# A change to a kernel

A Trainium2 kernel in Tile. Each change is traced through the code before it is run; then its result is given, and at the end why.

## The inputs

From the reference program:

~~~python
kernel_name = 'mk_adaln_d1_jaxref_r4_076eb0'
~~~

The reference program's inputs, by name, type and shape:

~~~text
L0_attn_hidden_states: float32 [2, 1024, 1024]
L0_attn_Wqkv: float32 [3072, 1024]
L0_attn_q_ln_w: float32 [1024]
L0_attn_q_ln_b: float32 [1024]
L0_attn_k_ln_w: float32 [1024]
L0_attn_k_ln_b: float32 [1024]
L0_attn_Wout: float32 [1024, 1024]
L0_ffn_Wg: float32 [2752, 1024]
L0_ffn_Wu: float32 [2752, 1024]
L0_ffn_Wd: float32 [1024, 2752]
L0_ffn_ag: float32 [2752]
L0_ffn_au: float32 [2752]
L0_ffn_ad: float32 [1024]
L0_c: float32 [2, 1024]
L0_wmod: float32 [1024, 6144]
~~~

## The kernel

This version passes the check below. Parts that the changes do not touch are left out, as marked.

~~~python
import itertools
from contextlib import ExitStack
import numpy as np
import concourse.bass as bass
import concourse.tile as tile
from concourse import mybir
from concourse.bass import ds, ts
from concourse.masks import make_identity
from concourse._compat import with_exitstack
FP = mybir.dt.float32
AF = mybir.ActivationFunctionType
ALU = mybir.AluOpType
PSUM = bass.MemoryType.PSUM
DRAM = bass.MemoryType.DRAM
P = 128
H = 32
HD = 32
# ... lines 18 to 50 left out
):
    nc = tc.nc
    B, S, D = x.shape
    INTER = wg_t.shape[1]
    KC = D // P
# ... lines 56 to 58 left out
    HALF = D // 2
    const = ctx.enter_context(tc.tile_pool(name="const", bufs=1))
    dram = ctx.enter_context(tc.tile_pool(name="dram", bufs=1, space=DRAM))
    x1_dram = [
        dram.tile([P, D], FP, tag=f"x1_{t}", name=f"x1_{t}") for t in range(B * NT)
    ]
    ident = const.tile([P, P], FP, name="ident")
    make_identity(nc, ident)
    ones = const.tile([P, P], FP, name="ones")
# ... lines 68 to 81 left out
        r0 = (h % 4) * HD
        nc.gpsimd.memset(qfac[r0 : r0 + HD, h // 4 : h // 4 + 1], -SCALE / SLOPES[h])
    R_QW = B * KC
    R_QB, R_KW, R_KB, R_AD = R_QW + KC, R_QW + 2 * KC, R_QW + 3 * KC, R_QW + 4 * KC
    R_AG = R_AD + KC
    R_AU = R_AG + NIC
    NR = R_AU + NIC
    vt = const.tile([P, NR], FP, name="vt")
    modt = const.tile([P, NMOD, KC, B], FP, name="modt")
    with tc.tile_pool(name="prep", bufs=1) as prep, tc.tile_pool(
        name="wmod", bufs=4
    ) as wmp, tc.tile_pool(name="prep_ps", bufs=6, space=PSUM) as pps, tc.tile_pool(
        name="prep_tp", bufs=1, space=PSUM
    ) as ptp:
        rows = prep.tile([P, P], FP, name="rows")
# ... lines 97 to 121 left out
        mrow = prep.tile([B, NMOD * D], FP, name="mrow")
# ... lines 123 to 145 left out
            sgn = prep.tile([P, KC, B], FP, tag="sgn", name=f"sgn{m}")
            nc.vector.tensor_scalar(sgn, modt[:, m], 0.0, 2.0, ALU.is_ge, ALU.mult)
            nc.vector.tensor_scalar_add(sgn, sgn, -1.0)
            mag = prep.tile([P, KC, B], FP, tag="mag", name=f"mag{m}")
# ... lines 150 to 154 left out
    def spread(dst, m, b, small, psum_tile):
        for k in range(KC):
            dg = small.tile([P, P], FP, tag="dg", name=f"dg_{m}_{b}_{k}")
            nc.vector.tensor_scalar_mul(dg, ident, modt[:, m, k, b : b + 1])
            nc.tensor.matmul(psum_tile[:, ts(k, P)], ones, dg, start=True, stop=True)
        nc.vector.tensor_copy(dst, psum_tile)
# ... lines 161 to 182 left out
    with tc.tile_pool(name="qkv", bufs=1) as qkvp:
        for b in range(B):
# ... lines 185 to 187 left out
            with tc.tile_pool(name="hT", bufs=1) as hp, tc.tile_pool(
                name="wq", bufs=12
            ) as wqp, tc.tile_pool(name="xin", bufs=2) as xp, tc.tile_pool(
                name="raw", bufs=2
            ) as rawp, tc.tile_pool(name="qsmall", bufs=4) as sm, tc.tile_pool(
                name="mm_ps", bufs=2, space=PSUM
            ) as mmp, tc.tile_pool(name="tp_ps", bufs=4, space=PSUM) as tpp:
# ... lines 195 to 207 left out
                def turn(part, t, raw):
                    dst, r_w, r_b = ((qT, R_QW, R_QB), (kT, R_KW, R_KB))[part]
                    transpose_affine(
                        lambda k: dst[:, k, ts(t, P)],
                        raw,
                        lambda k: vt[:, r_w + k : r_w + k + 1],
                        lambda k: vt[:, r_b + k : r_b + k + 1],
                        tpp,
                        f"qk{b}_{part}_{t}",
                    )
# ... lines 218 to 243 left out
            with tc.tile_pool(name="wo", bufs=1) as wop, tc.tile_pool(
                name="att", bufs=3
            ) as ap_, tc.tile_pool(name="tok", bufs=2) as tkp, tc.tile_pool(
                name="asmall", bufs=4
            ) as sm, tc.tile_pool(name="sc_ps", bufs=2, space=PSUM) as scp, tc.tile_pool(
                name="pt_ps", bufs=2, space=PSUM
            ) as ptp, tc.tile_pool(name="av_ps", bufs=2, space=PSUM) as avp:
# ... lines 251 to 258 left out
                        ao = tkp.tile([P, D], FP, tag="ao", name=f"ao_{b}_{qt}")
                        sums = sm.tile([P, H], FP, tag="sums", name=f"sums_{b}_{qt}")
# ... lines 261 to 351 left out
    with tc.tile_pool(name="ffn", bufs=1) as fp, tc.tile_pool(name="fsmall", bufs=3) as sm:
        x2 = [fp.tile([P, D], FP, tag=f"x2_{t}", name=f"x2_{t}") for t in range(B * NT)]
        h2T = [fp.tile([P, KC, 512], FP, tag=f"h2T_{g}", name=f"h2T_{g}") for g in range(B * S // 512)]
        gb = [fp.tile([P, D], FP, tag=f"gb{b}", name=f"gb{b}") for b in range(B)]
        with tc.tile_pool(name="xn", bufs=2) as xp, tc.tile_pool(
            name="tp2_ps", bufs=4, space=PSUM
        ) as tpp, tc.tile_pool(name="gb_ps", bufs=1, space=PSUM) as gbp:
            for b in range(B):
                gps = gbp.tile([P, D], FP, tag="gps", name=f"gbps_{b}")
# ... lines 361 to 374 left out
        with tc.tile_pool(name="wgu", bufs=2) as wp, tc.tile_pool(
            name="wd", bufs=2
        ) as wdp, tc.tile_pool(name="act", bufs=3) as acp, tc.tile_pool(
            name="gu_ps", bufs=2, space=PSUM
        ) as gup, tc.tile_pool(name="dn_ps", bufs=4, space=PSUM) as dnp:
# ... lines 380 to 390 left out
            pending = None
            for i in range(NIC):
# ... lines 393 to 408 left out
                for tb in range(B * S // 512):
# ... lines 410 to 428 left out
                    pending = (i, n, tb, act, wds[tb * 512 // S])
# ... lines 430 to 450 left out
):
    nc = tc.nc
    B, S, D = x.shape
    INTER = wg_t.shape[1]
    KC = D // P
    NT = S // P
    NIC = (INTER + P - 1) // P
    NMOD = wmod.shape[1] // D
    HALF = D // 2
    QB = 512
# ... lines 461 to 463 left out
    const = work.enter_context(tc.tile_pool(name="const", bufs=1))
    dram = ctx.enter_context(tc.tile_pool(name="dram", bufs=1, space=DRAM))
    x1_dram = [
        dram.tile([P, D], FP, tag=f"x1_{t}", name=f"x1_{t}") for t in range(B * NT)
    ]
    hop_dram = [
        [dram.tile([P, 7, KC // 2, P], FP, tag=f"hop_{b}_{j}", name=f"hop_{b}_{j}") for j in range(NT // 2)]
        for b in range(B)
    ]
    qk_dram = [
        [dram.tile([P, KC, S], FP, tag=f"qk_{b}_{r}", name=f"qk_{b}_{r}") for r in range(2)]
        for b in range(B)
    ]
    v_dram = [dram.tile([P, NT, D], FP, tag=f"v_{b}", name=f"v_{b}") for b in range(B)]
    ao_dram = [
        [dram.tile([P, KC, QB], FP, tag=f"ao_{b}_{qb}", name=f"ao_{b}_{qb}") for qb in range(S // QB)]
        for b in range(B)
    ]
    wt_dram = [
        dram.tile([P, 4, KC // 2, HALF], FP, tag=f"wt_{r}", name=f"wt_{r}") for r in range(4)
    ]
    sum_dram, rec_dram = (
        [
            [dram.tile([H, QB], FP, tag=f"{n}_{b}_{qb}", name=f"{n}_{b}_{qb}") for qb in range(S // QB)]
            for b in range(B)
# ... lines 489 to 494 stand in the diff
    NJ = NT // 2
    h2_dram = [
        [dram.tile([P, KC, 2, P], FP, tag=f"h2_{b}_{j}", name=f"h2_{b}_{j}") for j in range(NJ)]
        for b in range(B)
    ]
    bop_dram = {
        o: dram.tile([P, 7, NJ, 2, P], FP, tag=f"bop_{o}", name=f"bop_{o}") for o in OUTER
    }
    wd_dram = {
        o: dram.tile([P, NSB, 2, HALF], FP, tag=f"wdop_{o}", name=f"wdop_{o}")
        for o in ("T1", "T2", "T3", "T4")
    }
    AOUT = ("A11", "A12", "S2", "S1", "S3", "S4", "A22")
    act_dram = {
        q: dram.tile([P, NSB, 2, 2, HALF], FP, tag=f"act_{q}", name=f"act_{q}") for q in AOUT
    }
    rest_dram = [
        dram.tile([P, B, NJ, 2, P], FP, tag=f"actr_{r}", name=f"actr_{r}") for r in range(2)
    ]
    ident = const.tile([P, P], FP, name="ident")
    make_identity(nc, ident)
    ones = const.tile([P, P], FP, name="ones")
# ... lines 517 to 520 left out
    with tc.tile_pool(name="kwp", bufs=1) as kwp:
        for span, e, h0, h1 in ((128, 7, 0, 4), (256, 6, 4, 8), (QB, 4, 8, H)):
# ... lines 523 to 534 left out
    R_QW = B * KC
    R_QB, R_KW, R_KB, R_AD = R_QW + KC, R_QW + 2 * KC, R_QW + 3 * KC, R_QW + 4 * KC
    R_AG = R_AD + KC
    R_AU = R_AG + NIC
    NR = R_AU + NIC
    vt = const.tile([P, NR], FP, name="vt")
    modt = const.tile([P, NMOD, KC, B], FP, name="modt")
    MC = 32
    sc = const.tile([P, KC, MC], FP, name="sc")
    nc.gpsimd.memset(sc, 0.0)
    GC = 4 * 512
    def mod_product(ps, wm, k, n0):
        for n in range(2):
            tc.keep_in_program_order(
                nc.tensor.matmul(
                    ps[ts(n0 + n, MC), :], sc[:, k, :], wm[:, ts(n, 512)],
# ... lines 551 to 557 stand in the diff
            nc.tensor.transpose(psum_tile[:, r, :], mrow[:, ts(r, P)], ident)
        nc.vector.tensor_copy(
            modt[:, 2 * g : 2 * g + 2].rearrange("p m (h r) b -> p (m h) r b", r=4),
            psum_tile.rearrange("p r (n c) -> p n r c", c=MC)[:, :, :, 0:B],
        )
# ... lines 563 to 580 stand in the diff
        tc.keep_in_program_order(eng.dma_start(wm, wmod[ts(k, P), ds(g * GC + n0 * 512, 1024)]))
        return wm
    early = ctx.enter_context(ExitStack())
    qpools = [
        early.enter_context(tc.tile_pool(name=n, bufs=k))
        for n, k in (("a", 2), ("w", 1), ("raw", 4), ("part", 1), ("qs", 1), ("xin", 2), ("qsmall", 2))
    ]
    with tc.tile_pool(name="prep", bufs=1) as prep, tc.tile_pool(
        name="wmod", bufs=2 * KC
    ) as wmp, tc.tile_pool(name="prep_ps", bufs=1, space=PSUM) as pps:
# ... lines 591 to 609 left out
        rows = prep.tile([P, P], FP, name="rows")
        nc.vector.memset(rows, 0.0)
        for r, v in ((R_QW, q_ln_w), (R_QB, q_ln_b), (R_KW, k_ln_w), (R_KB, k_ln_b), (R_AD, ad)):
            nc.scalar.dma_start(rows[r : r + KC, :], v.rearrange("(k p) -> k p", p=P))
        full = INTER // P
        rest = INTER - full * P
        for r, v, at in ((R_AG, ag, 0), (R_AU, au, 64)):
            nc.scalar.dma_start(
                rows[r : r + full, :], v[0 : full * P].rearrange("(k p) -> k p", p=P)
            )
            if rest:
                nc.scalar.dma_start(
                    rows[r + full : r + full + 1, at : at + rest], v[full * P : INTER].rearrange("(o p) -> o p", o=1)
                )
        vps = pps.tile([P, P], FP, name="vps")
# ... lines 625 to 638 stand in the diff
        for m, t in enumerate(tiles):
            st = small.tile([P, 2, 6], FP, tag=f"st{m}", name=f"st_{nm}_{m}")
            for j in range(2):
                nc.vector.bn_stats(st[:, j, :], t[:, ts(j, HALF)])
            nc.vector.bn_aggr(mv[:, m, :], st)
        ve = small.tile([P, n], FP, tag="ve", name=f"ve_{nm}")
        nc.vector.tensor_scalar_add(ve, mv[:, :, 1], EPS)
        lv = small.tile([P, n], FP, tag="lv", name=f"lv_{nm}")
        nc.scalar.activation(lv, mv[:, :, 1], AF.Ln, bias=eps_t)
        rstd = small.tile([P, n], FP, tag="rstd", name=f"rstd_{nm}")
        nc.scalar.activation(rstd, lv, AF.Exp, scale=-0.5)
        fix = small.tile([P, n], FP, tag="fix", name=f"fix_{nm}")
# ... lines 651 to 659 left out
    TURN = 0.6
# ... lines 661 to 663 left out
    def matmul(*args, **kw_):
        return in_order(nc.tensor.matmul(*args, **kw_))
    def transpose(*args, **kw_):
        return in_order(nc.tensor.transpose(*args, **kw_))
    class Banks:
# ... lines 669 to 677 left out
        def turn(self):
            self.seen = self.made
            self.nt = (self.nt + 1) % len(self.others)
            return self.others[self.nt]
    SEVEN = (
        ("x", "A11", "B11", "P1"), ("y", "A12", "B21", "P2"), ("x", "S2", "T2", "U2"),
        ("y", "S1", "T1", "P5"), ("x", "S3", "T3", "U3"), ("y", "S4", "B22", "P53"),
        ("x", "A22", "T4", "U6"),
# ... lines 686 to 688 left out
    SLOT = {q: i for i, q in enumerate(("A11", "A12", "S3", "A22", "S1", "S2", "S4"))}
    def sums_a(a, e0, e1):
        v = {q: a[:, i] for q, i in SLOT.items()}
        e0.tensor_add(v["S1"], v["S3"], v["A22"])
# ... lines 693 to 705 stand in the diff
        if not made:
            nc.gpsimd.tensor_sub(bt["T1"], bt["T3"], bt["B11"])
# ... lines 708 to 716 stand in the diff
        for c_, qa, qb_, q in SEVEN:
            bank = x if c_ == "x" else y
            first = q in ("P1", "P2", "P5")
            for j in range(KC // 2):
                matmul(
                    bank, a(qa, j), bt[qb_][:, j, :],
# ... lines 723 to 729 stand in the diff
            yield from between(q)
    def turned(tile_, t_bank, dst, mul, add, g, shared=True):
        tp = t_bank.rearrange("p (j c) -> p j c", j=4)
        for j in range(4):
            transpose(tp[:, j, :], tile_[:, ts(4 * g + j, P)], ident)
        for j in range(4):
            k = 4 * g + j
            if j % 2 == 0 or not shared:
                nc.vector.tensor_scalar(dst(k), tp[:, j, :], mul(k), add(k), ALU.mult, ALU.add)
            else:
                nc.scalar.activation(dst(k), tp[:, j, :], AF.Identity, scale=mul(k), bias=add(k))
    def column(t, r):
        return lambda k: t[:, r + k : r + k + 1]
    class Todo:
# ... lines 744 to 747 left out
        def run(self, n, all_=False):
            for _ in range(min(n, len(self.list))):
                if not all_ and not self.banks.fresh():
                    return
                self.list.pop(0)(self.banks.turn())
                yield TURN
        def places(self, q0, n):
            order = [q for _, _, _, q in SEVEN]
            def between(q):
                if order.index(q) >= q0:
                    yield from self.run(n)
            return between
    def tokens(b, j, todo, ap_, xp, sm):
# ... lines 761 to 767 left out
        for m in range(2):
            for g in range(2):
                def go(bank, m=m, g=g):
                    q = (("A11", "A12"), ("S3", "A22"))[m][g]
                    turned(
                        xs[m], bank, lambda k: a[:, SLOT[q], k % 4, :],
                        lambda k: modt[:, 1, k, b : b + 1], lambda k: modt[:, 0, k, b : b + 1], g,
                    )
                    if (m, g) == (1, 1):
                        sums_a(a, nc.vector, nc.gpsimd)
                        nc.sync.dma_start(hop_dram[b][j], a)
# ... lines 779 to 781 left out
    def projections(b, pools, banks, places, extra=None):
        ap_, wp_, rawp, partp, qsp, xp, sm = pools
        todo = Todo(banks)
        made = {}
        if b == 0:
            made[0] = tokens(b, 0, todo, ap_, xp, sm)
        for part in range(3):
            bt = weights_b(wp_, wqkv_t[:, ts(part, D)], f"{b}_{part}", wt_dram[part], b > 0)
            for j in range(NT // 2):
# ... lines 791 to 807 left out
                def read(q, bank):
# ... lines 809 to 813 left out
                    dst = raws[m][:, ts(n, HALF)]
# ... lines 815 to 832 left out
                for m in range(2):
                    for g in range(2):
                        def go(bank, m=m, g=g, raws=raws, qs=qs, r_w=r_w, r_b=r_b, part=part, j=j):
                            turned(
                                raws[m], bank, lambda k: qs[:, k, m, :], column(vt, r_w), column(vt, r_b), g, b == 0
                            )
                            if (m, g) == (1, 1):
                                nc.sync.dma_start(
                                    qk_dram[b][part][:, :, ds(2 * j * P, 2 * P)],
                                    qs.rearrange("p k m t -> p k (m t)"),
                                )
# ... lines 844 to 857 left out
    def attention(pools, adders, banks):
# ... lines 859 to 874 left out
        def scores(b, qb, k, jb):
            qc, kc, _ = chunks[b, qb, k]
            y0 = max(qb * QB, jb * P)
# ... lines 878 to 882 left out
            for half in (1, 0):
# ... lines 884 to 888 left out
                for g in range(2):
                    r0 = (2 * half + g) * HD
# ... lines 891 to 915 left out
        def weigh(b, qb, k, jb, ps):
            y0 = max(qb * QB, jb * P)
# ... lines 918 to 929 left out
            if jb == last:
                ao = rsp.tile([P, QB], FP, tag="ao", name=f"aot_{b}_{k}_{qb}")
                nc.scalar.copy(ao, acc[0])
                nc.sync.dma_start(ao_dram[b][qb][:, k, :], ao)
            if jb:
                for half in range(2):
                    dst = acc[1][half][:, :, ds(off, n)]
                    adders[b](half, jb).tensor_add(dst, dst, ps[half][:, :, 0:n])
        def settle(b, qb, k, ps):
            sm = banks.turn()
# ... lines 940 to 962 left out
        for i, u in enumerate(UNITS + [None] * (LAG + 2)):
# ... lines 964 to 969 left out
            if i >= LAG and queue:
                b, qb, k, jb, ps = queue.pop(0)
# ... lines 972 to 991 left out
        for _ in dense:
            pass
    def alone(dense):
        for _ in dense:
            pass
# ... lines 997 to 1008 left out
    def down_weights(i, pool):
# ... lines 1010 to 1014 left out
        B11, B12, B21, B22 = (w[:, 2 * kh : 2 * kh + 2, n] for kh, n in ((0, 0), (0, 1), (1, 0), (1, 1)))
# ... lines 1016 to 1022 left out
    def out_weights(i, pool):
        w = pool.tile([P, 5, HALF], FP, tag="wos", name=f"wos_{i}")
        for kh in range(2):
            nc.sync.dma_start(w[:, 2 * kh : 2 * kh + 2], wout_t[ds((kh * 4 + i) * P, P), :].rearrange("p (n e) -> p n e", n=2))
# ... lines 1027 to 1031 left out
            nc.sync.dma_start(wt_dram[3][:, r, i], w[:, at])
    def down_operand(o, l, c):
        if o in wd_dram:
            return wd_dram[o][:, :, l, ts(c, 256)]
# ... lines 1036 to 1083 stand in the diff
                nc.sync.dma_start(xr, x[b, ts(qts[m], P), :])
                xs.append(xr)
            part_t = {}
            def read(q, bank):
                if q in ("P1", "U2", "P5"):
                    part_t[q] = partp.tile([P, 512], FP, tag=q, name=f"o{q}_{b}_{j}")
                    nc.scalar.copy(part_t[q], bank)
                    return
                m, n = QUAD[q]
                yg = partp.tile([P, 512], FP, tag=f"yg{n}", name=f"yg_{q}_{b}_{j}")
                if q == "U6":
                    nc.vector.tensor_mul(yg, ga[:, ts(n, HALF)], bank)
                else:
# ... lines 1097 to 1103 stand in the diff
            xn = []
            for m in range(2):
                t_ = tkp.tile([P, D], FP, tag="xn", name=f"xn_{b}_{qts[m]}", bufs=2)
                xn.append(t_)
            normalize(xs, xn, sm, f"f{b}_{j}")
            h2 = keep(b, j)
            for m in range(2):
                for g in range(2):
                    def go(bank, m=m, g=g, xn=xn, h2=h2, j=j):
                        turned(
                            xn[m], bank, lambda k: h2[:, k, m, :],
                            lambda k: modt[:, 4, k, b : b + 1], lambda k: modt[:, 3, k, b : b + 1], g, False,
                        )
                        if (m, g) == (1, 1):
                            nc.sync.dma_start(h2_dram[b][j], h2)
                            if b == 0:
# ... lines 1120 to 1131 stand in the diff
        nc.vector.tensor_sub(t1, lo1, t1)
        nc.vector.tensor_sub(t2, hi1, t1)
        nc.gpsimd.tensor_sub(t3, hi1, lo1)
        nc.gpsimd.tensor_sub(t4, t4, t2)
        for o, v, eng in (
            ("T2", t2, nc.vector), ("T1", t1, nc.vector), ("T3", t3, nc.gpsimd),
            ("B22", hi1, nc.vector), ("T4", t4, nc.gpsimd),
# ... lines 1139 to 1145 stand in the diff
        return nc.gpsimd if half and jb % 2 else nc.vector
    def rest_weights(pool):
        w = [pool.tile([P, KC, P], FP, name=f"restw{r}") for r in range(3)]
        (r0, n0), (r1, n1) = REST
        nc.gpsimd.memset(w[2], 0.0)
        for dst, src_, r, n in (
            (w[0], wg_t, r0, n0), (w[1], wu_t, r0, n0),
            (w[2][:, :, 0:n1], wg_t, r1, n1), (w[2][:, :, 64 : 64 + n1], wu_t, r1, n1),
# ... lines 1154 to 1169 stand in the diff
                for k in range(KC):
                    matmul(bank, rest_w[r][:, k, :], hl[:, k, :], start=(k == 0), stop=(k == KC - 1))
                ps.append(bank)
                yield 3.4
            sg = pool.tile([P, 2, 256], FP, tag="rsg", name=f"rsg_{b}_{j}")
            ac = pool.tile([P, 2, 256], FP, tag="rac", name=f"rac_{b}_{j}")
            nc.scalar.activation(sg[:, 0], ps[0], AF.Silu, scale=vt[:, R_AG + ib : R_AG + ib + 1])
            nc.scalar.activation(
                sg[64 : 64 + n1, 1], ps[2][0:n1], AF.Silu, scale=vt[0:n1, R_AG + ib + 1 : R_AG + ib + 2]
            )
            nc.vector.scalar_tensor_tensor(
                ac[:, 0], ps[1], vt[:, R_AU + ib : R_AU + ib + 1], sg[:, 0], ALU.mult, ALU.mult
            )
            nc.vector.scalar_tensor_tensor(
                ac[64 : 64 + n1, 1], ps[2][64 : 64 + n1],
                vt[64 : 64 + n1, R_AU + ib + 1 : R_AU + ib + 2], sg[64 : 64 + n1, 1], ALU.mult, ALU.mult,
            )
            nc.sync.dma_start(rest_dram[0][:, b, j], ac[:, 0].rearrange("p (h t) -> p h t", h=2))
            nc.sync.dma_start(
                rest_dram[1][0:n1, b, j], ac[64 : 64 + n1, 1].rearrange("p (h t) -> p h t", h=2)
            )
    def in_range(pool, psp):
# ... lines 1192 to 1196 left out
        lows = psp.tile([P, 512], FP, tag="rp", name="lows")[0:1, 0:P]
        transpose(lows, low, ident)
# ... lines 1199 to 1204 left out
    bankp = late_pools.enter_context(tc.tile_pool(name="bank", bufs=1, space=PSUM, side="right"))
    three = [bankp.tile([P, 512], FP, tag=f"bank{i}", name=f"bank{i}") for i in range(3)]
    with ExitStack() as st:
        five = st.enter_context(tc.tile_pool(name="five", bufs=1, space=PSUM))
        wmr = st.enter_context(tc.tile_pool(name="wmr", bufs=4))
# ... lines 1210 to 1215 stand in the diff
        pieces = [(g, k, n0) for k in range(KC) for g in sums for n0 in (0, 2)]
        AHEAD = 3
        loaded = [mod_load(wmr, nc.sync, *pieces[i]) for i in range(AHEAD)]
        left = list(range(len(pieces)))
        def late(todo, n):
            for i in left[:n]:
                def go(bank, i=i):
                    g, k, n0 = pieces[i]
                    if i + AHEAD < len(pieces):
                        loaded.append(mod_load(wmr, nc.sync, *pieces[i + AHEAD]))
                    mod_product(sums[g], loaded.pop(0), k, n0)
                todo.add(go)
            del left[:n]
        def extra(todo, n):
            if n in (1, 2, 5, 6):
                out_weights((1, 2, 5, 6).index(n), wosp)
            if n in (5, 7, 8, 9):
# ... lines 1233 to 1243 stand in the diff
            if us == "mark":
                break
        banks.others = banks.others[0:1]
        banks.nt = 0
    att = ctx.enter_context(ExitStack())
    apools = [
        att.enter_context(tc.tile_pool(name=n, bufs=k, side="right"))
        for n, k in (("chunk", 2), ("prob", 6), ("rs", 1))
    ] + [
        att.enter_context(tc.tile_pool(name=n, bufs=k, space=PSUM))
# ... lines 1254 to 1257 left out
    kept = {}
    right = {}
    def keep(b, j):
        pool, tag = (right["rest"], f"kept{j % 2}") if b == 1 and j >= NJ - 2 else (right["hb"], "h2")
        kept[b, j] = pool.tile([P, KC, 2, P], FP, tag=tag, name=f"h2t_{b}_{j}")
        return kept[b, j]
    out_args = []
    def dense_work():
        yield from dense0
        yield from projections(1, qpools, banks, 1)
        early.close()
        hbp = right["hb"] = ost.enter_context(tc.tile_pool(name="hb", bufs=1))
        wop = ost.enter_context(tc.tile_pool(name="wo", bufs=1))
        opools = [
            ost.enter_context(tc.tile_pool(name=n, bufs=k))
# ... lines 1273 to 1281 stand in the diff
    ]
# ... lines 1283 to 1307 stand in the diff
    STAGES = (
        ("A11", "B11", None, "X"), ("A12", "B21", "X", "C"), ("S2", "T2", "X", "X"),
        ("S1", "T1", None, "Z"), ("S3", "T3", "X", "X"), ("S4", "B22", "T", "T"),
        ("A22", "T4", "X", "X"),
    )
    CHAIN = tuple((c_, qa, qb_, q) for c_, qa, qb_, q in SEVEN)
    def merge(q, bank, to, frm, part_t, pool, nm):
        if q in ("P1", "U2", "P5"):
            m, n = {"P1": (0, 0), "U2": (0, 1), "P5": (1, 1)}[q]
            part_t[q] = pool.tile(list(bank.shape), FP, tag=f"{nm[0]}{q}", name=f"{nm}_{q}")
            if frm is None:
                nc.scalar.copy(part_t[q], bank)
# ... lines 1320 to 1329 left out
    with ExitStack() as ff:
        ffp = [ff.enter_context(tc.tile_pool(name="ff_b", bufs=4, space=PSUM, side="right"))]
        turns = [0]
        def ffbank(nm):
            turns[0] += 1
            return ffp[(turns[0] - 1) // 4 % 2].tile([P, 512], FP, tag="ff", name=nm)
        with ExitStack() as gu:
            def open_(name, bufs=1):
                return gu.enter_context(tc.tile_pool(name=name, bufs=bufs))
# ... lines 1339 to 1343 left out
                        W[mat][q] = (wlp if q == "A22" else wap if q[0] == "A" else wbp).tile(
                            [P, 4, 2, P], FP, tag=f"{mat}{q}", name=f"w{mat}{q}_{s}"
                        )
# ... lines 1347 to 1358 left out
                    nc.gpsimd.tensor_add(o["S1"], o["S3"], o["A22"])
                    nc.gpsimd.tensor_sub(o["S2"], o["S1"], o["A11"])
                    nc.gpsimd.tensor_sub(o["S3"], o["A11"], o["S3"])
                    nc.gpsimd.tensor_sub(o["S4"], o["A12"], o["S2"])
            def gate_inner(W, s, n_):
                ins = {}
                for mat in ("g", "u"):
                    v = W[mat][STAGES[n_][0]].rearrange("p (q c) l f -> p q c l f", q=2)
                    a11, a12, a21, a22 = v[:, 0, :, 0], v[:, 1, :, 0], v[:, 0, :, 1], v[:, 1, :, 1]
                    si = wip.tile([P, 4, 2, P], FP, tag=f"si{mat}", name=f"si{mat}_{s}_{n_}")
                    nc.gpsimd.tensor_add(si[:, 0], a21, a22)
                    nc.gpsimd.tensor_sub(si[:, 1], si[:, 0], a11)
                    nc.gpsimd.tensor_sub(si[:, 2], a11, a21)
                    nc.gpsimd.tensor_sub(si[:, 3], a12, si[:, 1])
                    ins[mat] = dict(
                        A11=a11, A12=a12, A22=a22, S1=si[:, 0], S2=si[:, 1], S3=si[:, 2], S4=si[:, 3]
                    )
                return ins
            def moving(s, n_, i):
                qb_ = CHAIN[i][2]
                bt = bsp.tile([P, NJ, 2, P], FP, tag="bt", name=f"bt_{s}_{n_}_{i}")
                nc.sync.dma_start(bt, bop_dram[STAGES[n_][1]][:, INNER.index(qb_)])
                return bt
# ... lines 1382 to 1397 stand in the diff
                gate_sums(W)
                res = {}
                def result(mat, x_):
                    if (mat, x_) not in res:
                        res[mat, x_] = {"X": rxp, "C": rcp}.get(x_, rzp).tile(
                            [P, 2, 2, 512], FP, tag=f"{mat}{x_}", name=f"{mat}{x_}_{s}",
                            bufs=2 if (mat, x_) == ("u", "X") else None,
                        )
                    return res[mat, x_]
                def final(x_, m, q):
                    g, u = res["g", x_], res["u", x_]
# ... lines 1409 to 1414 left out
                    if q != "A21":
                        nc.sync.dma_start(act_dram[q][:, s], u)
                for n_, (oa, ob, frm, to) in enumerate(STAGES):
# ... lines 1418 to 1420 left out
                    bank = {
                        (mat, c_): ffbank(f"{mat}{c_}_{s}_{n_}")
                        for mat in ("g", "u")
                        for c_ in ("x", "y")
                    }
                    part = {"g": {}, "u": {}}
                    tiles = {
                        mat: (None if frm is None else result(mat, frm), result(mat, to)) for mat in ("g", "u")
# ... lines 1429 to 1434 stand in the diff
                                nc.tensor.matmul(
                                    ps.rearrange("p (j t) -> p j t", j=NJ), ins[mat][qa][:, c2, :], bt[:, :, c2, :],
                                    start=(q in ("P1", "P2", "P5") and c2 == 0), stop=(c2 == 1),
                                    skip_group_check=True,
                                )
                            f_, t_ = tiles[mat]
                            merge(
                                q, ps, lambda m, n: t_[:, m, n, :],
                                None if f_ is None else (lambda m, n: f_[:, m, n, :]),
# ... lines 1444 to 1453 left out
                    elif oa == "S3":
                        for mat in ("g", "u"):
                            nc.gpsimd.tensor_add(res[mat, "Z"], res[mat, "X"], res[mat, "Z"])
                        final("Z", 1, "A22")
                    elif oa == "S4":
                        final("T", 0, "A21")
                    elif oa == "A22":
                        final("X", 1, "A12")
                a11, a12, a21, a22 = (res["u", x_] for x_ in ("C", "X", "T", "Z"))
                for l in range(2):
# ... lines 1464 to 1482 stand in the diff
            ra = [dlp.tile([P, B, NJ, 2, P], FP, name=f"ra{r}") for r in range(2)]
            rw = [dlp.tile([P, D], FP, name=f"rw{r}") for r in range(2)]
            for b in range(B):
                gb.append(dlp.tile([P, D], FP, name=f"gb{b}"))
            res = {}
            def finish(x_, b, n, i):
                c_ = res[x_, i]
                for th in range(2):
                    ps = ffbank(f"dr_{x_}_{i}_{th}")
                    for r, (_, rows_) in enumerate(REST):
                        nc.tensor.matmul(
                            ps, ra[r][0:rows_, b, i, th, :], rw[r][0:rows_, ts(n, HALF)],
# ... lines 1495 to 1502 left out
            for n_, (oa, ob, frm, to) in enumerate(STAGES):
# ... lines 1504 to 1509 left out
                nc.vector.tensor_sub(wt["T1"], wt["B12"], wt["B11"])
                nc.vector.tensor_sub(wt["T2"], wt["B22"], wt["T1"])
                nc.gpsimd.tensor_sub(wt["T3"], wt["B22"], wt["B12"])
                nc.gpsimd.tensor_sub(wt["T4"], wt["B21"], wt["T2"])
                for i in range(NJ):
# ... lines 1515 to 1519 left out
                    a11, a12, a21, a22 = v[:, :, 0, 0], v[:, :, 1, 0], v[:, :, 0, 1], v[:, :, 1, 1]
# ... lines 1521 to 1526 left out
                    bank = {
# ... lines 1528 to 1533 left out
                    for c_, qa, qb_, q in CHAIN:
                        for s in range(NSB):
                            nc.tensor.matmul(
                                bank[c_], ins[qa][:, s, :], wt[qb_][:, s, :],
# ... lines 1538 to 1540 left out
                        merge(
                            q, bank[c_], lambda m, n: t_[:, m, ts(n, 256)],
                            None if f_ is None else (lambda m, n: f_[:, m, ts(n, 256)]),
                            part, dpp, f"d_{n_}_{i}",
                        )
                    if oa == "A12":
                        if i == 0:
                            for r, (r0, rows_) in enumerate(REST):
# ... lines 1549 to 1557 stand in the diff
                        nc.gpsimd.tensor_add(res["T", i], res["X", i], res["Z", i])
                    elif oa == "S3":
                        nc.gpsimd.tensor_add(res["Z", i], res["X", i], res["Z", i])
                        finish("Z", 1, 1, i)
                    elif oa == "S4":
                        finish("T", 0, 1, i)
                    elif oa == "A22":
# ... lines 1565 to 1589 left out
def kernel(**inputs):
# ... lines 1591 to 1594 left out
    for name, transposed in _INS:
# ... lines 1596 to 1598 left out
        args.append(
            nc.dram_tensor(
# ... lines 1601 to 1604 left out
    args.append(nc.dram_tensor("out_0_dram", shape, FP, kind="ExternalOutput").ap())
# ... lines 1606 to 1609 left out
~~~

## The check

Each version is built for the chip and then run in the instruction-level simulator with its race detector on. The run must end, and the outputs must be finite and agree with the reference within bounds. A version can fail by a data race, a semaphore race, a deadlock, NaN or inf, wrong values, a read of memory that it has not written, or a refusal by the build. The simulator fills memory that was never written with NaN and refuses most reads of bytes that still belong to an earlier tile. Tile gives a tile its slot at its first write; tiles of one tag take their slots in the order in which the code first writes them, while other ready work may be reordered; a deadlock over slots is found when the kernel is built. The race detector takes semaphore waits and drains, with what follows from them, as order. Queue order serves between TensorE's matmuls and transposes, except in the row-tile case below; on another engine it does not order a compute instruction's write after an earlier compute instruction's read, whatever the distance. It also counts as data races, when nothing orders them, two engines on one PSUM bank and 32-partition quadrant, reads included; two matmuls from different row tiles of one tiling mode into one bank and quadrant; and two Pool instructions in which different Q7 cores both read or both write the same 16 partitions, the cores being counted from each operand's start partition. A wait on an engine's compute instruction covers its earlier compute instructions. Most reads of SBUF or PSUM bytes last written under another tensor's name are refused, padding included.

## Change 1, to the kernel above

~~~diff
--- before.py
+++ after.py
@@ -489,6 +489,7 @@
         ]
         for n in ("sum", "rec")
     )
+    gate_dram = {m: dram.tile([B, D], FP, tag=f"gate_{m}", name=f"gate_{m}") for m in (2, 5)}
     NSB = INTER // (4 * P)
     REST = [(r, min(P, INTER - r)) for r in range(NSB * 4 * P, INTER, P)]
     assert len(REST) == 2 and REST[0][1] == P and REST[1][1] <= 64 and B == 2
@@ -551,7 +552,7 @@
                     start=(k == 0), stop=(k == KC - 1),
                 )
             )
-    def mod_vectors(g, ps, pool, psum_tile):
+    def mod_vectors(g, ps, pool, psum_tile, adrow=None):
         mrow = pool.tile([P, 512], FP, tag="mrow", name=f"mrow_{g}")
         nc.vector.tensor_copy(mrow, ps)
         for r in range(4):
@@ -563,18 +564,20 @@
         for m in (2 * g, 2 * g + 1):
             if m in (1, 4):
                 nc.vector.tensor_scalar_add(modt[:, m], modt[:, m], 1.0)
-            if m in (2, 5):
-                sgn = pool.tile([P, KC, B], FP, tag="sgn", name=f"sgn{m}")
-                nc.vector.tensor_scalar(sgn, modt[:, m], 0.0, 2.0, ALU.is_ge, ALU.mult)
+            if m in gate_dram:
+                r0 = (m - 2 * g) * 2 * MC
+                row = mrow[r0 : r0 + 2 * MC, :]
+                sgn = pool.tile([P, 512], FP, tag="sgn", name=f"sgn{m}")[r0 : r0 + 2 * MC, :]
+                nc.vector.tensor_scalar(sgn, row, 0.0, 2.0, ALU.is_ge, ALU.mult)
                 nc.vector.tensor_scalar_add(sgn, sgn, -1.0)
-                mag = pool.tile([P, KC, B], FP, tag="mag", name=f"mag{m}")
-                nc.vector.tensor_mul(mag, sgn, modt[:, m])
-                nc.vector.tensor_scalar_max(mag, mag, 0.25)
-                nc.vector.tensor_mul(modt[:, m], sgn, mag)
-            if m == 5:
-                for b in range(B):
-                    nc.vector.tensor_mul(
-                        modt[:, 5, :, b], modt[:, 5, :, b], vt[:, R_AD : R_AD + KC]
+                nc.vector.tensor_mul(row, sgn, row)
+                nc.vector.tensor_scalar_max(row, row, 0.25)
+                nc.vector.tensor_mul(row, sgn, row)
+                if m == 5:
+                    nc.vector.tensor_mul(row, row, adrow[r0 : r0 + 2 * MC, :])
+                for n in range(2):
+                    nc.sync.dma_start(
+                        gate_dram[m][:, ts(n, 512)], mrow[r0 + n * MC : r0 + n * MC + B, :]
                     )
     def mod_load(pool, eng, g, k, n0):
         wm = pool.tile([P, 1024], FP, tag="wm", name=f"wm_{g}_{k}_{n0}")
@@ -625,14 +628,6 @@
         nc.tensor.transpose(vps, rows, ident)
         nc.vector.tensor_copy(vt, vps[:, 0:NR])
         nc.vector.tensor_scalar_mul(vt[:, R_QW : R_QB + KC], vt[:, R_QW : R_QB + KC], SCALE)
-    def spread(dst, m, b, small, psum_tile, ks=None):
-        for j, k in enumerate(range(KC) if ks is None else ks):
-            dg = small.tile([P, P], FP, tag="dg", name=f"dg_{m}_{b}_{k}")
-            nc.vector.tensor_scalar_mul(dg, ident, modt[:, m, k, b : b + 1])
-            tc.keep_in_program_order(
-                nc.tensor.matmul(psum_tile[:, ts(j, P)], ones, dg, start=True, stop=True)
-            )
-        nc.vector.tensor_copy(dst, psum_tile)
     def normalize(tiles, outs, small, nm):
         n = len(tiles)
         mv = small.tile([P, n, 2], FP, tag="mv", name=f"mv_{nm}")
@@ -693,13 +688,18 @@
         e0.tensor_sub(v["S2"], v["S1"], v["A11"])
         e1.tensor_sub(v["S3"], v["A11"], v["S3"])
         e1.tensor_sub(v["S4"], v["A12"], v["S2"])
-    def weights_b(pool, w, nm, sums=None, made=False):
+    def weights_b(pool, w, nm, sums, made):
         bt = {
             q: pool.tile([P, KC // 2, HALF], FP, tag=f"w{q}", name=f"w{q}_{nm}")
             for q in ("B11", "B21", "T3", "B22", "T1", "T2", "T4")
         }
-        for q, kh, n in (("B11", 0, 0), ("B21", 1, 0), ("T3", 0, 1), ("B22", 1, 1)):
-            if q != "T3" or not made:
+        blocks = {"B11": (0, 0), "B21": (1, 0), "T3": (0, 1), "B22": (1, 1)}
+        parts = {"T4": 0, "T1": 1, "T2": 2, "T3": 3}
+        for q in ("B11", "B21", "T2", "T1", "T3", "B22", "T4") if made else blocks:
+            if made and q in parts:
+                nc.sync.dma_start(bt[q], sums[:, parts[q]])
+            else:
+                kh, n = blocks[q]
                 nc.sync.dma_start(
                     bt[q], w[ds(kh * D // 2, D // 2), ds(n * HALF, HALF)].rearrange("(k p) f -> p k f", p=P)
                 )
@@ -708,9 +708,9 @@
             nc.vector.tensor_sub(bt["T2"], bt["B22"], bt["T1"])
             nc.gpsimd.tensor_sub(bt["T3"], bt["B22"], bt["T3"])
             nc.gpsimd.tensor_sub(bt["T4"], bt["B21"], bt["T2"])
-        if sums is not None:
-            for r, q in ((2, "T2"), (1, "T1"), (3, "T3"), (0, "T4")):
-                nc.sync.dma_start(*((bt[q], sums[:, r]) if made else (sums[:, r], bt[q])))
+        if not made:
+            for q in ("T2", "T1", "T3", "T4"):
+                nc.sync.dma_start(sums[:, parts[q]], bt[q])
         return bt
     def seven(a, bt, banks, read, between, grain):
         x, y = banks.pair()
@@ -723,7 +723,9 @@
                     start=(first and j == 0), stop=(j == KC // 2 - 1), skip_group_check=True,
                 )
                 if j % grain == grain - 1 and j < KC // 2 - 1:
+                    banks.made += 1
                     yield grain * MM
+                    yield from between(q)
             read(q, bank)
             banks.made += 1
             yield grain * MM
@@ -1036,48 +1038,46 @@
         kh, n = {"B11": (0, 0), "B21": (1, 0), "B22": (1, 1)}[o]
         rows_ = wd_t[0 : NSB * 4 * P, :].rearrange("(s m l p) e -> m l p s e", m=2, l=2, p=P)
         return rows_[kh, l][:, :, ds(n * HALF + c * 256, 256)]
+    def operand(b, j, ap_):
+        qb, y0 = 2 * j * P // QB, 2 * j * P % QB
+        rb = ap_.tile([P, KC, 2 * P], FP, tag="rb", name=f"rb_{b}_{j}")
+        for g in range(4):
+            nc.sync.dma_start(
+                rb[ts(g, HD)],
+                rec_dram[b][qb].rearrange("(k g) q -> g k q", g=4)[g][:, ds(y0, 2 * P)].partition_broadcast(HD),
+            )
+        a = {
+            q: ap_.tile(
+                [P, KC // 2, P], FP, tag=q, name=f"ao{q}_{b}_{j}",
+                bufs=2 if q in ("A21", "A22") else None,
+            )
+            for q in ("A11", "A12", "A21", "A22", "S1", "S2", "S4")
+        }
+        for m, kh, q, eng in (
+            (0, 0, "A11", nc.vector), (0, 1, "A12", nc.gpsimd), (1, 1, "A22", nc.vector), (1, 0, "A21", nc.gpsimd),
+        ):
+            nc.sync.dma_start(a[q], ao_dram[b][qb][:, ds(kh * 4, 4), ds(y0 + m * P, P)])
+            eng.tensor_mul(a[q], a[q], rb[:, ds(kh * 4, 4), ts(m, P)])
+        nc.vector.tensor_add(a["S1"], a["A21"], a["A22"])
+        nc.vector.tensor_sub(a["S2"], a["S1"], a["A11"])
+        a["S3"] = a["A21"]
+        nc.gpsimd.tensor_sub(a["S3"], a["A11"], a["A21"])
+        nc.gpsimd.tensor_sub(a["S4"], a["A12"], a["S2"])
+        return a
     gates = {}
-    def output(b, js, pools, banks, bt, todo, keep):
+    def output(b, js, pools, banks, bt, todo, keep, made={}):
         gap_, ap_, tkp, partp, hbp, sm = pools
         while (b, 2 * js[0] * P // QB) not in settled:
             yield None
         if b not in gates:
             gates[b] = gap_.tile([P, D], FP, tag="ga", name=f"ga_{b}")
-            for n in range(2):
-                spread(gates[b][:, ts(n, HALF)], 2, b, sm, banks.turn(), range(4 * n, 4 * n + 4))
-                yield TURN
+            nc.sync.dma_start(gates[b], gate_dram[2][b].partition_broadcast(P))
         ga = gates[b]
-        def operand(j):
-            qb, y0 = 2 * j * P // QB, 2 * j * P % QB
-            rb = ap_.tile([P, KC, 2 * P], FP, tag="rb", name=f"rb_{b}_{j}")
-            for g in range(4):
-                nc.sync.dma_start(
-                    rb[ts(g, HD)],
-                    rec_dram[b][qb].rearrange("(k g) q -> g k q", g=4)[g][:, ds(y0, 2 * P)].partition_broadcast(HD),
-                )
-            a = {
-                q: ap_.tile(
-                    [P, KC // 2, P], FP, tag=q, name=f"ao{q}_{b}_{j}",
-                    bufs=2 if q in ("A21", "A22") else None,
-                )
-                for q in ("A11", "A12", "A21", "A22", "S1", "S2", "S4")
-            }
-            for m, kh, q, eng in (
-                (1, 1, "A22", nc.vector), (1, 0, "A21", nc.gpsimd), (0, 0, "A11", nc.vector), (0, 1, "A12", nc.gpsimd),
-            ):
-                nc.sync.dma_start(a[q], ao_dram[b][qb][:, ds(kh * 4, 4), ds(y0 + m * P, P)])
-                eng.tensor_mul(a[q], a[q], rb[:, ds(kh * 4, 4), ts(m, P)])
-            nc.vector.tensor_add(a["S1"], a["A21"], a["A22"])
-            nc.vector.tensor_sub(a["S2"], a["S1"], a["A11"])
-            a["S3"] = a["A21"]
-            nc.gpsimd.tensor_sub(a["S3"], a["A11"], a["A21"])
-            nc.gpsimd.tensor_sub(a["S4"], a["A12"], a["S2"])
-            return a
         for j in js:
             while (b, 2 * j * P // QB) not in settled:
                 yield None
             qts = (2 * j, 2 * j + 1)
-            a = operand(j)
+            a = made.get((b, j)) or operand(b, j, ap_)
             xs = []
             for m in range(2):
                 xr = tkp.tile([P, D], FP, tag="xr", name=f"xr_{b}_{qts[m]}")
@@ -1097,7 +1097,7 @@
                     nc.vector.tensor_add(yg, part_t[MATE[q]], bank)
                     nc.gpsimd.tensor_mul(yg, yg, ga[:, ts(n, HALF)])
                 nc.gpsimd.tensor_add(xs[m][:, ts(n, HALF)], xs[m][:, ts(n, HALF)], yg)
-            yield from seven(lambda q, i: a[q][:, i, :], bt, banks, read, todo.places(2, 1), 2)
+            yield from seven(lambda q, i: a[q][:, i, :], bt, banks, read, todo.places(1, 1), 2)
             yield from todo.run(len(todo.list), True)
             for m in range(2):
                 nc.sync.dma_start(x1_dram[b * NT + qts[m]], xs[m])
@@ -1120,12 +1120,7 @@
                                 inner_b("B11", h2[:, 0 : KC // 2], j, hbp, nc.vector)
                                 inner_b("B21", h2[:, KC // 2 :], j, hbp, nc.vector)
                     todo.add(go)
-    def second_batch(j, pool, h1=None):
-        h0 = pool.tile([P, KC, 2, P], FP, tag="hl", name=f"h0_{j}", bufs=2)
-        if h1 is None:
-            h1 = pool.tile([P, KC, 2, P], FP, tag=f"kept{j % 2}", name=f"h1_{j}")
-            nc.sync.dma_start(h1, h2_dram[1][j])
-        nc.sync.dma_start(h0, h2_dram[0][j])
+    def second_batch(j, pool, h0, h1):
         oo = pool.tile([P, 2, KC // 2, 2, P], FP, tag="oo", name=f"oo_{j}")
         t1, t4, lo1, hi1 = h0[:, 0 : KC // 2], h0[:, KC // 2 :], h1[:, 0 : KC // 2], h1[:, KC // 2 :]
         t2, t3 = oo[:, 0], oo[:, 1]
@@ -1139,7 +1134,7 @@
         ):
             inner_b(o, v, j, pool, eng)
     OUT_US = 112.0
-    LEAD, DENSE0, DENSE1 = 16.0, 370.0, 160.0
+    LEAD, DENSE0, DENSE1 = 16.0, 370.0, 136.0
     def halves(half, jb):
         return (nc.vector, nc.gpsimd)[half]
     def mostly(half, jb):
@@ -1154,16 +1149,11 @@
         ):
             nc.sync.dma_start(dst, src_[:, ds(r, n)].rearrange("(k p) f -> p k f", p=P))
         return w
-    def rest_rows(pairs, rest_w, pool, psp, kept={}):
+    def rest_rows(pairs, rest_w, pool, psp, tiles):
         n1 = REST[1][1]
         ib = 4 * NSB
         for b, j in pairs:
-            if (b, j) in kept:
-                hl = kept[b, j].rearrange("p k h t -> p k (h t)")
-            else:
-                hl = pool.tile([P, KC, 2, P], FP, tag="hl", name=f"hl_{b}_{j}", bufs=2)
-                nc.sync.dma_start(hl, h2_dram[b][j])
-                hl = hl.rearrange("p k h t -> p k (h t)")
+            hl = tiles[b, j].rearrange("p k h t -> p k (h t)")
             ps = []
             for r in range(3):
                 bank = psp.tile([P, 512], FP, tag="rp", name=f"rest_{b}_{j}_{r}")[:, 0:256]
@@ -1210,6 +1200,8 @@
         mrw = st.enter_context(tc.tile_pool(name="mrw", bufs=1))
         wosp = st.enter_context(tc.tile_pool(name="wos", bufs=1))
         nxp = st.enter_context(tc.tile_pool(name="next", bufs=1))
+        adrow = mrw.tile([P, 512], FP, name="adrow")
+        nc.gpsimd.memset(adrow, 1.0)
         more = [five.tile([P, 512], FP, tag=f"more{i}", name=f"more{i}") for i in range(5)]
         banks = Banks(three[0:2], three[2:3] + more[2:5])
         sums = {g: more[g - 1] for g in range(1, NMOD // 2)}
@@ -1233,11 +1225,17 @@
                 tokens(1, (5, 7, 8, 9).index(n), todo, nxp, nxp, qpools[-1])
             if 4 <= n < 9:
                 late(todo, 7)
+            if n == 4:
+                for b in range(B):
+                    for q in range(2):
+                        nc.sync.dma_start(adrow[64 + 32 * q + b, :], ad[ts(q, 512)])
             if n == 9:
                 assert not left
                 for g, ps in sums.items():
                     todo.add(
-                        lambda bank, g=g, ps=ps: mod_vectors(g, ps, mrw, bank.rearrange("p (r c) -> p r c", r=4))
+                        lambda bank, g=g, ps=ps: mod_vectors(
+                            g, ps, mrw, bank.rearrange("p (r c) -> p r c", r=4), adrow
+                        )
                     )
         dense0 = projections(0, qpools, banks, 2, extra)
         for us in dense0:
@@ -1273,9 +1271,10 @@
             for n, k in (("oga", 1), ("ao", 1), ("tok", 4), ("opart", 1))
         ]
         opools += [hbp, ost.enter_context(tc.tile_pool(name="osmall", bufs=2))]
+        made = {(0, 0): operand(0, 0, opools[1])}
         bt = weights_b(wop, wout_t, "o", wt_dram[3], True)
         out_args.extend((opools, banks, bt, Todo(banks), keep))
-        yield from output(0, range(NJ), *out_args)
+        yield from output(0, range(NJ), *out_args, made)
         yield from output(1, range(NJ // 2), *out_args)
     att_us = [
         sum(2 * unit_us(*u) for u in UNITS if u[0] == b) + 1.2 * len(GROUPS) / B for b in range(B)
@@ -1283,25 +1282,40 @@
     def share(a):
         if a < att_us[0]:
             return LEAD + DENSE0 * a / (0.98 * att_us[0])
-        return LEAD + DENSE0 + DENSE1 * (a - att_us[0]) / att_us[1]
+        return LEAD + DENSE0 + DENSE1 * max(a - att_us[0] - 8.0, 0.0) / (att_us[1] - 8.0)
     together(attention(apools, (halves, mostly), banks), dense_work(), share)
     att.close()
     opools, _, bt, todo, _ = out_args
     rest_st = ctx.enter_context(ExitStack())
     rest_pool = right["rest"] = rest_st.enter_context(tc.tile_pool(name="rest", bufs=1, side="right"))
     rps = rest_st.enter_context(tc.tile_pool(name="rest_ps", bufs=4, space=PSUM))
+    def fetch(b, j):
+        kept[b, j] = rest_pool.tile(
+            [P, KC, 2, P], FP, tag=f"kept{j % 2}" if b else "hl", name=f"hl_{b}_{j}", bufs=1 if b else 2
+        )
+        nc.sync.dma_start(kept[b, j], h2_dram[b][j])
+    fetch(0, 0)
     rest_w = rest_weights(rest_pool)
-    late_rows = ((1, NJ - 2), (1, NJ - 1))
-    def rows(pairs):
-        return rest_rows(pairs, rest_w, rest_pool, rps, {k: v for k, v in kept.items() if k in late_rows})
+    for b, j in ((1, 0), (0, 1), (1, 1)):
+        fetch(b, j)
+    def rows(*pairs):
+        return rest_rows(pairs, rest_w, rest_pool, rps, kept)
+    def second(j):
+        second_batch(j, rest_pool, kept[0, j], kept[1, j])
     def alternate(att, dense, att_us, dense_us):
         together(att, dense, lambda a: dense_us * a / att_us)
-    alone(rows([(0, 0), (0, 1)]))
+    alone(rows((0, 0), (1, 0)))
+    second(0)
     in_range(rest_pool, rps)
-    alternate(rows([(0, 2)]), output(1, range(NJ // 2, NJ), *out_args), 10.3, OUT_US / 2)
-    alone(rows([(0, 3), (1, 0)]))
-    alternate(rows([(1, 1)]), todo.run(len(todo.list), True), 10.3, 3.0)
-    alone(rows(late_rows))
+    def between():
+        yield from rows((0, 1), (1, 1))
+        second(1)
+    alternate(between(), output(1, range(NJ // 2, NJ), *out_args), 20.6, 0.6 * OUT_US / 2)
+    fetch(0, 2)
+    fetch(0, 3)
+    alternate(rows((0, 2), (1, 2)), todo.run(len(todo.list), True), 20.6, 6.0)
+    second(2)
+    alone(rows((0, 3), (1, 3)))
     ost.close()
     late_pools.close()
     pinned[0] = False
@@ -1382,16 +1396,14 @@
             W = gate_weights(0)
             ins = gate_inner(W, 0, 0)
             bts = [moving(0, 0, i) for i in range(6)]
-            for j in (NJ - 2, NJ - 1):
-                second_batch(j, rest_pool, kept[1, j])
-            for j in range(NJ - 2):
-                second_batch(j, rest_pool)
+            second(3)
             rest_st.close()
             ffp.append(ff.enter_context(tc.tile_pool(name="ff_a", bufs=4, space=PSUM)))
             ptp, rxp, rcp, rzp, asp, dwp = (
                 open_("fpart"), open_("resx"), open_("resc"), open_("resz"), open_("asum"), open_("wdsum")
             )
             slices = iter(range(4 * NSB))
+            pending = []
             for s in range(NSB):
                 if s:
                     W = gate_weights(s)
@@ -1429,6 +1441,8 @@
                     }
                     for e, (c_, qa, qb_, q) in enumerate(CHAIN):
                         bt = bts[e] if e < len(bts) else moving(s, n_, e)
+                        for _ in range(min(len(pending), 2 if e == 0 else 1)):
+                            pending.pop(0)()
                         for mat in ("g", "u"):
                             ps = bank[mat, c_]
                             for c2 in range(2):
@@ -1464,19 +1478,25 @@
                     sm_ = {
                         q: asp.tile([P, 2, 512], FP, tag=q, name=f"as{q}_{s}_{l}") for q in ("S1", "S2", "S4")
                     }
-                    nc.vector.tensor_add(sm_["S1"], a21[:, l], a22[:, l])
-                    nc.vector.tensor_sub(sm_["S2"], sm_["S1"], a11[:, l])
-                    nc.vector.tensor_sub(a21[:, l], a11[:, l], a21[:, l])
-                    nc.vector.tensor_sub(sm_["S4"], a12[:, l], sm_["S2"])
-                    for q, v in (*sm_.items(), ("S3", a21[:, l])):
-                        nc.sync.dma_start(act_dram[q][:, s, l], v)
+                    def go(q, op, dst, x_, y_, s=s, l=l):
+                        op(dst, x_, y_)
+                        nc.sync.dma_start(act_dram[q][:, s, l], dst)
+                    for q, op, dst, x_, y_ in (
+                        ("S1", nc.vector.tensor_add, sm_["S1"], a21[:, l], a22[:, l]),
+                        ("S2", nc.vector.tensor_sub, sm_["S2"], sm_["S1"], a11[:, l]),
+                        ("S3", nc.vector.tensor_sub, a21[:, l], a11[:, l], a21[:, l]),
+                        ("S4", nc.vector.tensor_sub, sm_["S4"], a12[:, l], sm_["S2"]),
+                    ):
+                        pending.append(lambda go=go, r=(q, op, dst, x_, y_): go(*r))
+            for p_ in pending:
+                p_()
         with tc.tile_pool(name="aq", bufs=2) as aqp, tc.tile_pool(name="wdq", bufs=1) as wdp, tc.tile_pool(
             name="wdt", bufs=1
         ) as wtp, tc.tile_pool(
             name="ais", bufs=2
         ) as aip, tc.tile_pool(name="dres", bufs=1) as drp, tc.tile_pool(
             name="dpart", bufs=1
-        ) as dpp, tc.tile_pool(name="fin", bufs=3) as fnp, tc.tile_pool(name="fsmall", bufs=2) as sm, tc.tile_pool(
+        ) as dpp, tc.tile_pool(name="fin", bufs=3) as fnp, tc.tile_pool(
             name="drest", bufs=1
         ) as dlp:
             gb = []
@@ -1549,9 +1569,7 @@
                                 nc.sync.dma_start(ra[r][0:rows_], rest_dram[r][0:rows_])
                                 nc.sync.dma_start(rw[r][0:rows_], wd_t[ds(r0, rows_), :])
                             for b in range(B):
-                                for n in range(2):
-                                    gps = ffbank(f"gbps_{b}_{n}")
-                                    spread(gb[b][:, ts(n, HALF)], 5, b, sm, gps, range(4 * n, 4 * n + 4))
+                                nc.sync.dma_start(gb[b], gate_dram[5][b].partition_broadcast(P))
                         finish("C", 0, 0, i)
                     elif oa == "S1":
                         res["T", i] = drp.tile([P, 2, HALF], FP, tag=f"T{i}", name=f"dT_{i}")
~~~

### Trace

1. The diff, hunk by hunk.
 - DRAM tiles `gate_dram[2]`, `gate_dram[5]`, [B, D], are added.
 - `mod_vectors` does sign and magnitude on 64 rows of `mrow`, with a [P, 512] `sgn`, then stores to `gate_dram`. `adrow` replaces the use of `vt`.
 - `spread` goes.
 - `weights_b` loads in order of use.
 - `seven` adds `banks.made += 1` and `between(q)` in mid-product.
 - `operand` moves out of `output`; `gates` load by broadcast; `places(1, 1)` is used.
 - `second_batch` and `rest_rows` take tiles from their caller.
 - `adrow` is allocated, set to 1.0, and loaded at n == 4.
 - `made` holds an early `operand(0, 0)`; `share` is altered.
 - The tail gets `fetch`, new row pairs, and early `second(0..2)`; `second(3)` comes later.
 - `act_dram` sums go through `pending`.
 - `gb` loads from `gate_dram[5]`, and pool "fsmall" goes.

2. Gate rows. `ps[ts(n0 + n, MC), :]` gives four 32-row strips of 512 columns, so D = 1024, KC = 8. For g = 1, m = 2: `r0 = 0`. For g = 2, m = 5: `r0 = 64`. Are rows beyond B defined? `sc` is memset to 0.0 and MC = 32 columns are multiplied, so those rows are 0 and stay finite. Strip n of the half holds d = 512n..512n+511, and `mrow[r0 + n * MC : r0 + n * MC + B, :]` goes to `ts(n, 512)`: both halves of `gate_dram[m]` are written. All Vector inputs start at `r0`, in one quadrant, as the Trainium skill's Vector engine page wants. The transposes read `mrow` earlier in program order, so the in-place writes come behind them.

3. `adrow`. The memset covers 128 rows; loads put `ad[ts(q, 512)]` in rows 64, 65 (q = 0) and 96, 97 (q = 1). Strips 2 and 3 of g = 2 start at 64 and 96, so the columns match. The use is added at n == 9, after the loads at n == 4. An integer row index against a 1-D source has equal shapes; how the builder keeps the partition there is not printed.

4. `weights_b`. With `made`, the loads are B11, B21 from `w`, T2, T1, T3 from `sums[:, 2]`, `[:, 1]`, `[:, 3]`, then B22 from `w`, T4 from `sums[:, 0]`. Without it, the four `blocks` load and `parts` stores use the same indices. Every one of the seven tiles is written once before `seven` reads it.

5. `seven`. Could the mid-product `between(q)` disturb an open accumulation? `run` takes `banks.turn()`, a bank from `others`, while `x, y` come from `banks.pair()`; the construction `Banks(three[0:2], three[2:3] + more[2:5])` keeps them apart. The late products go to `sums`, three further uses ordered on TensorE.

6. Early operand. `operand(0, 0, opools[1])` reads `rec_dram[0][0]` and `ao_dram[0][0]` with no test of `settled`, which `output` still has. Is (0, 0) settled by then? The call follows `projections(1, ...)`, and `share` sets that to finish near 98 % of batch 0's attention. With the printed pacing qb = 0 is probably past, but the order of `UNITS` is left out. Open, a possible fault only.

7. `pending`. Eight closures per slice. In the next slice, stage 0 pops 2 at e = 0 and 1 at each of e = 1..6: 2 + 6 = 8, all gone in stage 0. Does stage 0 first write a tile that a closure still reads? Stage 0 writes X, and ("u", "X") has `bufs=2`; C, T and Z are written from stage 1 on. The `S1`, `S2`, `S4` tiles of l = 0 have all their accesses before the first write for l = 1. The last eight run inside the `gu` block. This closes.

8. `fetch` and `h2_dram`. `fetch` issues `nc.sync.dma_start(kept[b, j], h2_dram[b][j])`. The four early calls are (0, 0), (1, 0), (0, 1), (1, 1), placed directly after `att.close()` and `rest_weights`. Who writes `h2_dram[b][j]`? The line `nc.sync.dma_start(h2_dram[b][j], h2)`, inside `go`, under `(m, g) == (1, 1)`. So the store exists in the program only once the fourth `go` of that j has been popped from `todo`.

9. Trips of `output`. NJ = 4. In trip j, `seven(...)` and then `yield from todo.run(len(todo.list), True)` empty the list of the previous trip; then come `normalize`, `keep(b, j)` and four `todo.add(go)`. After `todo.add(go)` the function ends, next line `def second_batch`. By hand:
 - (0, 0): seven runs, four go's of (0, 0) queue.
 - (0, 1): these are drained, `h2_dram[0][0]` is stored, four of (0, 1) queue.
 - (1, 0): drains (0, 3).
 - (1, 1): drains (1, 0), so `h2_dram[1][0]` is stored; four go's of (1, 1) queue.
 `dense_work` ends with `yield from output(1, range(NJ // 2), *out_args)`, that is j = 0, 1, and nothing follows it before `att_us = [`.

10. Does anything empty the list before the fetch of (1, 1)? After `together(...)`: `att.close()`, the unpacking of `out_args`, pool openings, `fetch(0, 0)`, `rest_weights`, then the loop with (1, 1). No `todo.run` stands among them. `together` is handed the attention generator, `dense_work()` and `share`, and `Todo(banks)` is made inside `dense_work`; draining the dense generator cannot pop what `output` leaves behind. The first pops come in `alternate(between(), output(1, range(NJ // 2, NJ), *out_args), ...)`, after `rows((0, 0), (1, 0))`, `second(0)` and `in_range`.

11. Was the older order different? There, `rows([(1, 1)])` stood after `output(1, range(NJ // 2, NJ))`, whose first trip drains (1, 1). Now the read precedes the only write in program order. Tile derives its order from the traced sequence, so the later store merely becomes a write after this read. No wait can bring the data in first. Does `kept[1, 1]` from `keep` save it? No: `fetch` replaces that entry with a "kept1" tile filled from the unwritten DRAM tile, and both `rows((0, 1), (1, 1))` and `second(1)` read it.

12. The rest, briefly. `fetch(0, 0)`, `(1, 0)` and `(0, 1)` read stored data by step 9. `fetch(0, 2)` reuses "hl" (bufs 2) after `second(0)`. (1, 2) and (1, 3) come from `keep` in the rest pool. `gb` reads `gate_dram[5]` long after its store.

13. Weighing. Step 6 is only possible; step 10 holds on every schedule: the load of `h2_dram[1][1]` is traced before any instruction writes it. The bytes are unwritten, NaN in the simulator; the root is the read of memory never written. The forecast is a failure of that kind, with NaN as its likely neighbour in the naming.

Verdict before the run: it reads memory that it has not written, or goes out of bounds (chance of passing: 6 in 100).

### Result

The version produced NaN or inf.

~~~text
NonfiniteError: h2_1_1_117 has 262144 nan elements, 100%
~~~

## Trying a fix

Steps 8 to 11 found it: `h2_1_1` is the `h2_dram[1][1]` tile, and 262144 is 128·8·2·128, all of it. A repair must trace its store before `fetch(1, 1)`; draining `todo` there keeps the early fetches and the new row pairs.

~~~diff
--- before.py
+++ after.py
@@ -1297,4 +1297,5 @@
     fetch(0, 0)
     rest_w = rest_weights(rest_pool)
+    alone(todo.run(len(todo.list), True))
     for b, j in ((1, 0), (0, 1), (1, 1)):
         fetch(b, j)
~~~

The drain traces the remaining closures of (1, 1), the last of which stores `h2_dram[1][1]`, so the fetch becomes a read after that write and waits for it. The banks and the `hb` tile are still open, and a later drain of an empty list does nothing. No space is added. The remaining risk is a fault in the later stages, such as `pending`, which the NaN stopped from showing. Chance of passing: 85 in 100.

The patched version passed the check.

The run confirms that draining `todo` before the loop cures the fault: the store is traced ahead of `fetch(1, 1)`. It does not show how the simulator would rule on other orders, and the patched version was not run on a chip. Given up is the use of those four closures as filler inside the next trip's `seven`. By the same reasoning a drain at the end of `dense_work` would also trace the store before the load; that was not run.

## Why change 1 failed

The rule is the code's trace order: Tile takes dependencies from the access history, so a store traced after a load only has to follow it. Before the change, the later `output` call's first trip drained the list ahead of that load. A chip would be harmed too (not run): the program itself loads whatever those DRAM bytes held, and `rows` and `second(1)` use it.

The trace in hindsight. Steps 9 and 10 decided it, and they hold. The run showed the fault as NaN, which step 13 named only as "its likely neighbour".

False steps. Step 5 says "three further uses": `sums` covers `range(1, NMOD // 2)`, with gates m up to 5, so it holds two banks, `more[0]` and `more[1]`. Step 4 says that each tile is "written once": without `made`, `T3` is loaded and then overwritten in place by `nc.gpsimd.tensor_sub(bt["T3"], bt["B22"], bt["T3"])`. Step 8 puts all four early fetches after `rest_weights`, but `fetch(0, 0)` stands before it. None of these slips touches the verdict.

Step 6 guessed ("probably past") since the order of `UNITS` is left out. The patched version keeps that early `operand(0, 0, opools[1])`, so the doubt is settled for the simulator's check. Step 3 left the row indexing of `adrow` to unseen builder behaviour; the patched version keeps it too.

To carry over. When a change moves a read earlier and the write that feeds it sits in a queued closure, find the line that pops that closure, and check that it is traced before the read, above all for the last item queued.
